# A change to a kernel

A Trainium2 kernel in raw Bass. Each change is traced through the code before it is run; then its result is given, and at the end why.

## The inputs

The reference program's inputs, by name, type and shape:

~~~text
L0_attn_x: float32 [8, 512, 128]
L0_attn_W_DKV: float32 [128, 32]
L0_attn_W_UK: float32 [32, 128]
L0_attn_W_UV: float32 [32, 128]
L0_attn_W_UQ: float32 [128, 128]
L0_attn_W_O: float32 [128, 128]
L0_ffn_U1: float32 [128, 32]
L0_ffn_V1: float32 [32, 512]
L0_ffn_b1: float32 [512]
L0_ffn_U2: float32 [512, 32]
L0_ffn_V2: float32 [32, 128]
L0_ffn_b2: float32 [128]
L1_attn_W_A: float32 [128, 128]
L1_attn_W_B: float32 [128, 128]
L1_attn_W_C: float32 [128, 128]
L1_ffn_w_gate: int32 [384, 128]
L1_ffn_w_up: int32 [384, 128]
L1_ffn_w_down: int32 [128, 384]
~~~

## The kernel

This version passes the check below. Parts that the changes do not touch are left out, as marked.

~~~python
from contextlib import ExitStack
import concourse.bass as bass
from concourse import mybir
F32 = mybir.dt.float32
BF16 = mybir.dt.bfloat16
I32 = mybir.dt.int32
ALU = mybir.AluOpType
ACT = mybir.ActivationFunctionType
AX_X = mybir.AxisListType.X
P = 128
SEQ = 512
BLK = SEQ // P
HEADS, HD = 16, 8
HPQ = 4
QUADS = HEADS // HPQ
LAT = 32
RANK = 32
TERMS = 6
# ... lines 19 to 24 left out
EPS_NORM = 1e-12
POWER_ITERS = 10
CH = 16
DEQUANT = 1.0 / 127.0
def bass_postln_stack(nc, x_in, w_dkv, w_uk, w_uv, w_uq, w_o, u1, v1, b1, u2, v2, b2,
                      w_a, w_b, w_c, w_gate, w_up, w_down, out):
    B = x_in.shape[0]
    FF = v1.shape[1]
    FC = FF // P
    HID = w_gate.shape[0]
    HC = HID // P
    NQ = B * QUADS
    NG = B * SEQ // P // 4
    NB = B * SEQ // CH // P
    SCALE = 1.0 / HD ** 0.5
    TILES = [(j, h, 1, P * (BLK - j)) for j in (0, 1) for h in range(4)]
    TILES += [(2, 0, 2, 2 * P), (2, 2, 2, 2 * P), (3, 0, 4, P)]
    NT = len(TILES)
    P_OFF = [0]
# ... lines 44 to 47 left out
    with ExitStack() as ctx:
        def sb(name, shape, dt=F32):
            return ctx.enter_context(nc.sbuf_tensor(name, shape, dt))
        def sem(name):
            return ctx.enter_context(nc.semaphore(name))
        bank_s1 = ctx.enter_context(nc.psum_tensor("bank_s1", [P, 3, 512], F32))
        bank_s2 = ctx.enter_context(nc.psum_tensor("bank_s2", [P, 3, 512], F32))
        bank_ctx = ctx.enter_context(nc.psum_tensor("bank_ctx", [P, 512], F32))
        bank_misc = ctx.enter_context(nc.psum_tensor("bank_misc", [P, 512], F32))
        misc_bf = bank_misc[:, :].bitcast(BF16)
        ident = sb("ident", [P, P])
        ident_bf = sb("ident_bf", [P, P], BF16)
        causal = sb("causal", [P, P], BF16)
        ones = sb("ones", [P, P])
        wuq_sb = sb("wuq_sb", [P, P])
        wdkv_sb = sb("wdkv_sb", [P, LAT])
        wuk_pad = sb("wuk_pad", [P, 4, P])
        wuv_pad = sb("wuv_pad", [P, 4, P])
        wo_sb = sb("wo_sb", [P, P])
        u1_sb = sb("u1_sb", [P, RANK])
        v1_pad = sb("v1_pad", [P, 4, FF])
        b1_sb = sb("b1_sb", [P, FC])
        u2_sb = sb("u2_sb", [P, FC, RANK])
        v2_pad = sb("v2_pad", [P, 4, P])
        b2_row = sb("b2_row", [1, 4 * P])
        w_nat = sb("w_nat", [P, 3, P])
        w_tr = sb("w_tr", [P, 3, P])
        wi = sb("wi", [P, 3 * HC, P], I32)
        wf = sb("wf", [P, 3 * HC, P])
        wT = sb("wT", [P, 3 * HC, P])
        u_vec = sb("u_vec", [P, 3])
# ... lines 79 to 87 stand in the diff
        latT = sb("latT", [P, P])
# ... lines 89 to 102 left out
        xtok = sb("xtok", [P, NB, CH, P])
# ... lines 104 to 113 left out
        rstd = sb("rstd", [P, 4])
# ... lines 115 to 122 stand in the diff
        o2 = 2 * HC * 512
        hid2T = flat[:, 0:o2].rearrange("p (a c n) -> p a c n", a=2, c=HC)
# ... lines 125 to 130 stand in the diff
        s_rowi = sem("filler_rows_written")
        s_pset = sem("pool_constants_set")
        s_vset = sem("value_buffers_set")
        s_x = sem("x_loaded")
        s_xtok = sem("xtok_loaded")
        s_wi = sem("weights_dequantized")
        s_ident = sem("identities_set")
# ... lines 138 to 150 stand in the diff
        s_hi = sem("high_parts_ready")
# ... lines 152 to 169 left out
        s_res = sem("residual_ready")
# ... lines 171 to 180 left out
        s_gelu = sem("gelu_done")
# ... lines 182 to 191 stand in the diff
        s_cya = sem("carry_level_added")
# ... lines 193 to 197 left out
        s_sil = sem("silu_done")
# ... lines 199 to 210 stand in the diff
            if r == 0 and b + 1 < B:
                uses.append(("K", 7))
            if r == 1 and b + 1 < B:
                uses.append(("V", 7))
            if r == 2 and b + 2 < B:
                uses.append(("X", 7))
# ... lines 217 to 223 stand in the diff
        PER_LOOP = misc_base[17] - misc_base[9]
        LOOPS = (NQ - 8) // 8
        class Period:
            def __init__(self, base, it=None):
                self.base, self.it = base, it
                self.uses = [name for name, _ in misc_uses(base)]
                self.slots = {}
                for name, s in misc_uses(base):
                    self.slots.setdefault(s, []).append(name)
            def k(self, per, plus=0):
                static = self.base * per + plus
                return static if self.it is None else self.it * (8 * per) + static
# ... lines 236 to 241 stand in the diff
            def last_static(self):
                return self.base
# ... lines 244 to 257 left out
        x_tok_dram = x_in.rearrange("b t d -> (b t) d").rearrange("(g p l) d -> g p l d", p=P, l=CH)
        out_dram = out.rearrange("b t d -> (b t) d").rearrange("(g p l) d -> g p l d", p=P, l=CH)
        groups = [(j // 2, j % 2) for j in range(NG)]
        def ln_index(which, j):
            if which == 1:
                return 0 if j == 0 else 2 * j - 1
            return 2 * j + 2 if j + 1 < NG else 2 * j + 1
        LN_D1 = 2 * NG
# ... lines 266 to 273 left out
        WEIGHT_DMAS = 0
        SD = 16 * TERMS
        @block.sync
        def _(sp):
            def load(dst, src):
# ... lines 279 to 308 stand in the diff
                    sp.dma_start(q_rows[seq_par, :, r, :], filler[:, 0, :]).then_inc(s_rowi, 16)
                    sp.dma_start(k_rows[seq_par, :, r, :], filler[:, 1, :]).then_inc(s_rowi, 16)
            def load_x(batch, uses):
                sp.wait_ge(s_mf, uses)
                sp.dma_start(x_nat[:, :, :], x_dram[batch]).then_inc(s_x, 16)
# ... lines 314 to 323 left out
            def load_quad(slot, seq_par, quad, written):
# ... lines 325 to 329 left out
                sp.dma_start(k_ring[0:ROWS + 2, slot, :, :],
                             k_rows[seq_par, heads].rearrange("h r n -> r h n")).then_inc(s_qk[slot], 16)
            def place_max(slot, use):
                sp.wait_ge(s_mr, use)
# ... lines 334 to 340 stand in the diff
            sp.wait_ge(s_rowi, 16 * 8)
            load_quad(0, 0, 0, SD)
# ... lines 343 to 349 stand in the diff
                r4, r8 = n.base % QUADS, n.base % 8
# ... lines 351 to 371 left out
            for j, (l4, g) in enumerate(groups):
                last_ln = LN_D1 + (2 * j + 2 if j + 1 < NG else 2 * j + 1)
                sp.wait_ge(s_ln, 4 * (last_ln + 1))
                sp.dma_start(out_dram[g][:, 4 * l4:4 * l4 + 4, :],
                             xtok[:, g, 4 * l4:4 * l4 + 4, :]).then_inc(s_out, 16)
# ... lines 377 to 391 stand in the diff
            nc.gpsimd.tensor_copy(ident_bf[:, :], ident[:, :]).then_inc(s_ident, 1)
            def value(v):
                return v if isinstance(v, int) else pool.to_reg(v)
            def split(which, use, count):
                use = value(use)
                pool.wait_ge(s_pset, 2)
                pool.wait_ge(s_mr, use)
                nc.gpsimd.tensor_copy(parts[:, which, 1, :], rest[:, which, :]).then_inc(s_mid, 1)
# ... lines 400 to 409 stand in the diff
                pool.wait_ge(s_exp, exps)
                blk = probs[:, n.base % 2, P_OFF[j]:P_OFF[j + 1]].rearrange("p (h c) -> p h c", h=HPQ)[:, :, 0:P]
                nc.gpsimd.affine_select(out=blk, in_=blk, compare_op=ALU.is_ge, fill=0.0, base=0,
                                        pattern=[[0, HPQ], [1, P]], channel_multiplier=-1).then_inc(s_msk, 1)
            def period(n):
                mask(n, 0)
                mask(n, 1)
                if "K" in n.uses:
                    pool.wait_ge(s_kw, n.b(SD, SD))
# ... lines 419 to 439 stand in the diff
            def copy_high(which, use, written):
                act.wait_ge(s_mf, use)
                if written is not None:
                    act.wait_ge(s_kw if which else s_qw, written)
                nc.scalar.activation(parts[:, which, 0, :], bank_misc[:, :], ACT.Copy).then_inc(s_hi, 1)
            def copy_latent(use):
                act.wait_ge(s_mf, use)
                nc.scalar.activation(latT[:, :], bank_misc[:, 0:P], ACT.Copy).then_inc(s_mr, 1)
            def copy_v(par, use):
                act.wait_ge(s_mf, use)
                nc.scalar.activation(v_aug[:, par, :, :, 0:HD],
                                     bank_misc[:, :].rearrange("p (k h d) -> p k h d", k=BLK, h=HEADS),
                                     ACT.Copy).then_inc(s_mr, 1)
            def copy_max_rows(use, placed):
                act.wait_ge(s_mf, use)
# ... lines 455 to 470 stand in the diff
            def period(n):
                r8 = n.base % 8
                for t, (j, h0, heads, cols) in enumerate(TILES):
                    act.wait_ge(s_s2, n.k(NT, t + 1))
                    dst = probs[:, n.base % 2, P_OFF[j] + h0 * cols:P_OFF[j] + (h0 + heads) * cols]
# ... lines 476 to 480 left out
                    for name in n.slots.get(t, []):
# ... lines 482 to 491 left out
                        elif name == "C":
                            copy_latent(n.misc("C"))
# ... lines 494 to 500 stand in the diff
                act.wait_ge(s_tp, tp_index(1, j) + 1)
# ... lines 502 to 505 left out
            def copy_low(j):
                act.wait_ge(s_u1, j + 1)
# ... lines 508 to 519 stand in the diff
                        act.wait_ge(s_u2, j - 1)
                    nc.scalar.activation(hidT[:, j % 2, c, :], bank_s2[:, (FC * j + c) % 3, :],
                                         ACT.Gelu_apprx_tanh, bias=b1_sb[:, c:c + 1]).then_inc(s_gelu, 1)
# ... lines 523 to 528 left out
                    act.wait_ge(s_v2, j)
# ... lines 530 to 547 stand in the diff
                    if i >= 2:
                        act.wait_ge(s_hid, i - 1)
# ... lines 550 to 561 stand in the diff
# ... lines 562 to 564 left out
# ... lines 565 to 606 stand in the diff
                if low_done is not None:
                    dve.wait_ge(s_low, low_done)
                nc.vector.tensor_tensor(rest[:, which, :], bank_misc[:, :], parts[:, which, 0, :],
                                        ALU.subtract).then_inc(s_mr, 1)
# ... lines 611 to 615 left out
            def negate_max(par, quad1):
                dve.wait_ge(s_max, quad1 * NT)
                nc.vector.tensor_scalar(neg_max[:, par, :, 0, :], row_max[:, par, :, :], -1.0, None,
                                        ALU.mult).then_inc(s_nhi, 1)
                dve.wait_ge(s_nhi, quad1)
# ... lines 621 to 632 stand in the diff
                dve.wait_ge(s_mf, use)
                v = bank_misc[:, :].rearrange("p (k h c) -> p k h c", k=BLK, h=HPQ)
# ... lines 635 to 640 left out
            def store_ctxT(use, dst):
                dve.wait_ge(s_mf, use)
                nc.vector.tensor_copy(dst, bank_misc[:, :]).then_inc(s_mr, 1)
            def period(n):
# ... lines 645 to 650 stand in the diff
                    for name in n.slots.get(t, []):
                        if name == "T1":
                            normalize_ctx((r4 - 1) % QUADS, n.misc("T1"), n.k(1))
                        elif name == "T3":
                            dst = ctxT[:, (n.base // QUADS - 1) * SEQ:(n.base // QUADS) * SEQ] if n.it is None \
                                else ctxT[:, bass.ds(n.b(SEQ, -SEQ), SEQ)]
                            store_ctxT(n.misc("T3"), dst)
                        elif name == "K":
# ... lines 659 to 664 stand in the diff
            ln_calls = [0]
            def layer_norm(ready, count, bank, l4, g, plus_mask):
# ... lines 667 to 686 left out
            for j in range(NG):
# ... lines 688 to 703 stand in the diff
                                      ).then_inc(s_h, 1)
            NC = SEQ // CH
# ... lines 706 to 717 left out
            for j in range(NG):
# ... lines 719 to 729 left out
                layer_norm(s_dn, j + 1, bank_s1[:, 1 + j % 2, :], *groups[j], None)
# ... lines 731 to 756 stand in the diff
            def project_x(use, loaded):
                use_misc(use)
                pe.wait_ge(s_x, loaded)
                for i in range(BLK):
                    last = tr(bank_misc[:, i * P:(i + 1) * P], x_nat[:, i, :], ident[:, :])
                last.then_inc(s_mf, 1)
            def project_q(use):
                use_misc(use)
                mm(bank_misc[:, :], wuq_sb[:, :], xT[:, :], start=True, stop=True).then_inc(s_mf, 1)
            def project_latent(use):
                use_misc(use)
                for i in range(BLK):
                    last = mm(bank_misc[32 * i:32 * i + 32, 0:P], wdkv_sb[:, :], xT[:, i * P:(i + 1) * P],
                              start=True, stop=True)
                last.then_inc(s_mf, 1)
            def project_k(use):
                use_misc(use)
                for i in range(BLK):
                    last = mm(bank_misc[:, i * P:(i + 1) * P], wuk_pad[:, i, :], latT[:, :], start=True, stop=True)
                last.then_inc(s_mf, 1)
            def project_v(use):
                use_misc(use)
                mm(bank_misc[:, :], latT[:, :], wuv_pad[:, :, :].rearrange("p i d -> p (i d)"),
                   start=True, stop=True).then_inc(s_mf, 1)
# ... lines 781 to 804 left out
            def pv_block(n, j, back):
# ... lines 806 to 815 left out
                for h in range(HPQ):
                    last = mm(bank_ctx[32 * h:32 * h + 32, j * P:SEQ],
                              v_aug[:, (base // QUADS) % 2, j, quad * HPQ + h, :], p_j[:, h, :],
                              start=(j == 0), stop=(j == BLK - 1))
                if j == BLK - 1:
# ... lines 821 to 827 stand in the diff
                return static if n.it is None else n.it * PER_LOOP + static
# ... lines 829 to 839 left out
            def transpose_max(par, use, ready):
                use_misc(use)
                pe.wait_ge(s_nm, ready)
                for i in range(BLK):
# ... lines 844 to 864 stand in the diff
# ... lines 865 to 869 left out
                    for name in n.slots.get(t, []):
# ... lines 871 to 882 left out
                        elif name == "Q":
# ... lines 884 to 889 stand in the diff
                        pv_block(n, 1, 0)
            run_periods(pe, period)
            end = Period(NQ - 1)
# ... lines 893 to 928 left out
            for j in range(NG):
# ... lines 930 to 956 left out
                if j >= 1:
                    pe.wait_ge(s_res, ln_index(2, j - 1) + 1)
                mm(bank_ctx[:, :], low2T[:, :], v2_pad[:, :, :].rearrange("p i d -> p (i d)"),
# ... lines 960 to 981 stand in the diff
# ... lines 982 to 985 left out
                last = mm(bank_s2[:, l % 3, 0:NB * P], w_tr[:, 1, :], x_l, start=True, stop=(l == 0))
                if l >= 1:
                    pe.wait_ge(s_h, l)
                    last = mm(bank_s2[:, l % 3, 0:NB * P], w_tr[:, 0, :],
# ... lines 990 to 1006 stand in the diff
                    mm(bank_s1[:, 0, i * P:(i + 1) * P], h_loc[:, l, g, :], w_tr[:, 2, :], start=True, stop=False)
                    last = mm(bank_s1[:, 0, i * P:(i + 1) * P],
# ... lines 1009 to 1050 left out
def kernel(**inputs):
# ... lines 1052 to 1057 left out
    for name in _INS:
        a = _np.ascontiguousarray(inputs[name])
        arrays[f"in_{name}_dram"] = a
        args.append(nc.dram_tensor(f"in_{name}_dram", a.shape, _mybir.dt.from_np(a.dtype), kind="ExternalInput").ap())
# ... lines 1062 to 1066 left out
~~~

## The check

Each version is built for the chip and then run in the instruction-level simulator with its race detector on. The run must end, and the outputs must be finite and agree with the reference within bounds. A version can fail by a data race, a semaphore race, a deadlock, NaN or inf, wrong values, a read of memory that it has not written, or a refusal by the build. The simulator fills memory that was never written with NaN and refuses most reads of bytes that still belong to an earlier tile.

## Change 1, to the kernel above

~~~diff
--- before.py
+++ after.py
@@ -79,9 +79,12 @@
         v_vec = sb("v_vec", [P, 3])
         raw = sb("raw", [P, 3])
         sq = sb("sq", [P, 3])
-        nrm = sb("nrm", [P, 3])
-        nrm_e = sb("nrm_e", [P, 3])
-        rnrm = sb("rnrm", [P, 3])
+        bits = sb("bits", [P, 3], I32)
+        root = sb("root", [P, 3], I32)
+        rootf = root[:, :].bitcast(F32)
+        mhalf = sb("mhalf", [P, 3])
+        t1 = sb("t1", [P, 3])
+        t2 = sb("t2", [P, 3])
         rsig = sb("rsig", [P, 3])
         x_nat = sb("x_nat", [P, BLK, P])
         xT = sb("xT", [P, SEQ])
@@ -115,8 +118,7 @@
         eps_col = sb("eps_col", [P, 1])
         h_loc = v_aug[:, :, :, :, :].rearrange("p a k h c -> p (a k h c)").rearrange(
             "p (l g c) -> p l g c", l=CH, g=NB)
-        pw = sb("pw", [P, 2, 2, P])
-        pwT16 = sb("pwT16", [P, 5, P])
+        pw = sb("pw", [P, 8, 2, P])
         capow = sb("capow", [P, CH, P])
         carry = sb("carry", [P, B, SEQ // CH])
         carry_in = sb("carry_in", [P, B, SEQ // CH])
@@ -125,6 +127,9 @@
         x3T = flat[:, o2:o2 + 1024].rearrange("p (a n) -> p a n", a=2)
         sil = flat[:, o2 + 1024:o2 + 2048].rearrange("p (a n) -> p a n", a=2)
         s_w = sem("weights_loaded")
+        s_wq = sem("query_latent_weights_loaded")
+        s_wkv = sem("key_value_weights_loaded")
+        s_wabc = sem("recurrence_weights_loaded")
         s_wpad = sem("weight_padding_zeroed")
         s_ring0 = sem("rings_zeroed")
         s_fill = sem("filler_rows_set")
@@ -138,13 +143,8 @@
         s_wtp = sem("weight_transposed")
         s_wtc = sem("weight_copied")
         s_eps = sem("eps_set")
-        s_mv = sem("matvec_done")
-        s_raw = sem("matvec_copied")
-        s_sq = sem("squares_ready")
-        s_ss = sem("square_sums_done")
-        s_nrm = sem("norms_ready")
+        s_u0 = sem("start_vector_set")
         s_nch = sem("norm_steps")
-        s_vec = sem("vectors_normalized")
         s_scaled = sem("matrices_scaled")
         s_mf = sem("misc_filled")
         s_mr = sem("misc_freed")
@@ -182,10 +182,6 @@
         s_u2 = sem("low2_done")
         s_u2c = sem("low2_copied")
         s_v2 = sem("mlp_done")
-        s_pp = sem("power_done")
-        s_pc = sem("power_copied")
-        s_ca = sem("capow_done")
-        s_cac = sem("capow_copied")
         s_st1 = sem("scan_step_done")
         s_h = sem("scan_step_copied")
         s_cy = sem("carry_level_done")
@@ -199,12 +195,32 @@
         s_hid = sem("hidden2_ready")
         s_dn = sem("down_done")
         s_out = sem("output_written")
+        N_HALF = 2 * POWER_ITERS + 1
+        SPEC_RES = {1: 0, 2: 1, 3: 2, 5: 3, 6: 4, 7: 5}
+        SPEC_PRE, SPEC_PER = 3, 6
+        NSTEP = 16
+        def spectral_at(n):
+            if n == 25:
+                return N_HALF
+            if 1 <= n <= 24 and n % 8 in SPEC_RES:
+                return SPEC_PRE + SPEC_PER * ((n - 1) // 8) + SPEC_RES[n % 8]
+            return None
+        LATE_USES = [("W0", 25, 8), ("W1", 26, 1), ("W2", 26, 8)]
+        LATE_USES += [(f"P{k}", 27 + k // 2, (1, 8)[k % 2]) for k in range(8)]
+        G_STEPS = {"G0": (0, 1, 27, 10), "G1": (1, 2, 28, 7), "G2": (2, 4, 29, 7), "G3": (4, 8, 30, 7),
+                   "G4": (8, 12, 31, 1), "G5": (12, 16, 31, 7)}
+        LATE_USES += [(name, g[2], g[3]) for name, g in G_STEPS.items()]
         def misc_uses(n):
             uses = []
             if n >= 1:
                 uses.append(("T1", 5))
             if n + 1 < NQ:
                 uses.append(("T2", 3))
+            if spectral_at(n) is not None:
+                uses += [("SA", 1), ("SB", 4)]
+            for name, period, slot in LATE_USES:
+                if period == n:
+                    uses.append((name, slot))
             b, r = divmod(n, QUADS)
             if r == 0 and b >= 1:
                 uses.append(("T3", 9))
@@ -217,7 +233,10 @@
             if r == 3 and b + 2 < B:
                 uses += [("Q", 7), ("C", 10)]
             return sorted(uses, key=lambda u: u[1])
-        PRE_USES = ["X", "Q", "C", "K", "V", "X", "Q", "C", "T2"]
+        PRE_USES = ["X", "Q", "C", "K", "V", "WT", "SA0", "SB0", "X", "Q", "C",
+                    "SA1", "SB1", "SA2", "SB2", "T2"]
+        U_X0, U_Q0, U_C0, U_K0, U_V0, U_WT, U_SA0, U_SB0, U_X1, U_Q1, U_C1, U_SA1, U_SB1, U_SA2, U_SB2, U_T2 = \
+            range(1, len(PRE_USES) + 1)
         misc_base = [len(PRE_USES)]
         for n in range(NQ):
             misc_base.append(misc_base[-1] + len(misc_uses(n)))
@@ -236,6 +255,10 @@
             def b(self, per, plus=0):
                 static = self.base // QUADS * per + plus
                 return static if self.it is None else self.it * (2 * per) + static
+            def half(self):
+                h = spectral_at(self.base)
+                return h, (lambda per, plus: h * per + plus if self.it is None
+                           else self.it * (SPEC_PER * per) + h * per + plus)
             def misc(self, name):
                 static = misc_base[self.base] + self.uses.index(name) + 1
                 return static if self.it is None else self.it * PER_LOOP + static
@@ -279,30 +302,16 @@
                 nonlocal WEIGHT_DMAS
                 sp.dma_start(dst, src).then_inc(s_w, 16)
                 WEIGHT_DMAS += 1
-            for n, w in enumerate((w_a, w_b, w_c)):
-                load(w_nat[:, n, :], w)
-            load(wuq_sb[:, :], w_uq)
-            load(wdkv_sb[:, :], w_dkv)
             sp.dma_start(x_nat[:, :, :], x_dram[0]).then_inc(s_x, 16)
-            sp.wait_ge(s_wpad, 1)
+            for dst, src in ((wuq_sb[:, :], w_uq), (wdkv_sb[:, :], w_dkv)):
+                sp.dma_start(dst, src).then_inc(s_wq, 16)
+            sp.wait_ge(s_wpad, 2)
             for j in range(4):
                 r = slice(32 * j, 32 * j + 32)
-                load(wuk_pad[r, j, :], w_uk)
-                load(wuv_pad[r, j, :], w_uv)
-                load(v1_pad[r, j, :], v1)
-                load(v2_pad[r, j, :], v2)
-            load(wo_sb[:, :], w_o)
-            load(u1_sb[:, :], u1)
-            load(u2_sb[:, :, :], u2.rearrange("(c p) r -> p c r", p=P))
-            with nc.allow_non_contiguous_dma(reason="512 biases, once"):
-                load(b1_sb[:, :], b1.rearrange("(c p) -> p c", p=P))
-            for i in range(4):
-                load(b2_row[:, i * P:(i + 1) * P], b2.rearrange("(a d) -> a d", a=1))
-            load(wi[:, 0:HC, :], w_gate.rearrange("(c p) d -> p c d", p=P))
-            load(wi[:, HC:2 * HC, :], w_up.rearrange("(c p) d -> p c d", p=P))
-            load(wi[:, 2 * HC:3 * HC, :], w_down.rearrange("d (c h) -> d c h", h=P))
-            for g in range(NB):
-                sp.dma_start(xtok[:, g, :, :], x_tok_dram[g]).then_inc(s_xtok, 16)
+                sp.dma_start(wuk_pad[r, j, :], w_uk).then_inc(s_wkv, 16)
+                sp.dma_start(wuv_pad[r, j, :], w_uv).then_inc(s_wkv, 16)
+            for n, w in enumerate((w_a, w_b, w_c)):
+                sp.dma_start(w_nat[:, n, :], w).then_inc(s_wabc, 16)
             sp.wait_ge(s_fill, 2)
             for seq_par in range(2):
                 for r in range(ROWS, ROWS + 2):
@@ -334,7 +343,7 @@
                 for part in range(2):
                     sp.dma_start(q_ring[ROWS + part:ROWS + part + 1, slot, :, :],
                                  max_rows[HPQ * part:HPQ * part + HPQ, :]).then_inc(s_mdma, 16)
-            load_x(1, 1)
+            load_x(1, U_X0)
             write_queries(0, 1)
             write_keys(0, 2)
             sp.wait_ge(s_ring0, 2)
@@ -343,7 +352,24 @@
             load_quad(1, 0, 1, SD)
             load_quad(2, 0, 2, SD)
             write_queries(1, 3)
-            place_max(0, 9)
+            sp.wait_ge(s_wpad, 4)
+            for j in range(4):
+                r = slice(32 * j, 32 * j + 32)
+                load(v1_pad[r, j, :], v1)
+                load(v2_pad[r, j, :], v2)
+            load(wo_sb[:, :], w_o)
+            load(u1_sb[:, :], u1)
+            load(u2_sb[:, :, :], u2.rearrange("(c p) r -> p c r", p=P))
+            with nc.allow_non_contiguous_dma(reason="512 biases, once"):
+                load(b1_sb[:, :], b1.rearrange("(c p) -> p c", p=P))
+            for i in range(4):
+                load(b2_row[:, i * P:(i + 1) * P], b2.rearrange("(a d) -> a d", a=1))
+            load(wi[:, 0:HC, :], w_gate.rearrange("(c p) d -> p c d", p=P))
+            load(wi[:, HC:2 * HC, :], w_up.rearrange("(c p) d -> p c d", p=P))
+            load(wi[:, 2 * HC:3 * HC, :], w_down.rearrange("d (c h) -> d c h", h=P))
+            for g in range(NB):
+                sp.dma_start(xtok[:, g, :, :], x_tok_dram[g]).then_inc(s_xtok, 16)
+            place_max(0, U_T2)
             def value(v):
                 return v if isinstance(v, int) else sp.to_reg(v)
             def period(n):
@@ -377,15 +403,14 @@
             sp.wait_ge(s_out, 16 * NG)
         @block.gpsimd
         def _(pool):
-            nc.gpsimd.memset(wuk_pad[:, :, :], 0.0)
-            nc.gpsimd.memset(wuv_pad[:, :, :], 0.0)
-            nc.gpsimd.memset(v2_pad[:, :, :], 0.0)
-            nc.gpsimd.memset(v1_pad[:, :, :], 0.0).then_inc(s_wpad, 1)
             nc.gpsimd.memset(ones[:, :], 1.0).then_inc(s_pset, 1)
+            pool.wait_ge(s_pset, 1)
+            nc.gpsimd.affine_select(out=ident[:, :], in_=ones[:, :], compare_op=ALU.is_equal, fill=0.0,
+                                    base=0, pattern=[[1, P]], channel_multiplier=-1).then_inc(s_ident, 1)
+            nc.gpsimd.memset(wuk_pad[:, :, :], 0.0).then_inc(s_wpad, 1)
+            nc.gpsimd.memset(wuv_pad[:, :, :], 0.0).then_inc(s_wpad, 1)
             nc.gpsimd.memset(causal[:, :], 0.0).then_inc(s_pset, 1)
             pool.wait_ge(s_pset, 2)
-            nc.gpsimd.affine_select(out=ident[:, :], in_=ones[:, :], compare_op=ALU.is_equal, fill=0.0,
-                                    base=0, pattern=[[1, P]], channel_multiplier=-1).then_inc(s_ident, 1)
             nc.gpsimd.affine_select(out=causal[:, :], in_=causal[:, :], compare_op=ALU.is_ge, fill=MASKED,
                                     base=0, pattern=[[-1, P]], channel_multiplier=1).then_inc(s_ident, 1)
             pool.wait_ge(s_ident, 1)
@@ -400,10 +425,12 @@
                 pool.wait_ge(s_mid, count)
                 nc.gpsimd.tensor_tensor(parts[:, which, 2, :], rest[:, which, :], parts[:, which, 1, :],
                                         ALU.subtract).then_inc(s_low, 1)
-            split(0, 2, 1)
-            split(1, 4, 2)
+            split(0, U_Q0, 1)
+            split(1, U_K0, 2)
+            nc.gpsimd.memset(v2_pad[:, :, :], 0.0).then_inc(s_wpad, 1)
+            nc.gpsimd.memset(v1_pad[:, :, :], 0.0).then_inc(s_wpad, 1)
             pool.wait_ge(s_qw, SD)
-            split(0, 7, 3)
+            split(0, U_Q1, 3)
             def mask(n, j):
                 exps = value(n.k(NT, (4, 8, 10, 11)[j]))
                 pool.wait_ge(s_pset, 2)
@@ -419,21 +446,15 @@
                     split(1, n.misc("K"), n.b(2, 4))
                 mask(n, 2)
                 mask(n, 3)
+                if n.base == 0:
+                    pool.wait_ge(s_w, 16 * WEIGHT_DMAS)
+                    nc.gpsimd.tensor_scalar(wf[:, :, :], wi[:, :, :], DEQUANT, None, ALU.mult).then_inc(s_wi, 1)
                 if "Q" in n.uses:
                     pool.wait_ge(s_qw, n.b(SD, 2 * SD))
                     split(0, n.misc("Q"), n.b(2, 5))
             run_periods(pool, period)
         @block.scalar
         def _(act):
-            def spectral_half(count):
-                act.wait_ge(s_mv, count)
-                nc.scalar.activation(sq[:, :], bank_ctx[:, 0:3], ACT.Square).then_inc(s_sq, 1)
-                act.wait_ge(s_ss, count)
-                nc.scalar.activation(nrm[:, :], bank_s2[:, 0, 0:3], ACT.Sqrt).then_inc(s_nrm, 1)
-            with act.Fori(0, POWER_ITERS) as it:
-                spectral_half(it * 2 + 1)
-                spectral_half(it * 2 + 2)
-            spectral_half(2 * POWER_ITERS + 1)
             def copy_x(use):
                 act.wait_ge(s_mf, use)
                 nc.scalar.activation(xT[:, :], bank_misc[:, :], ACT.Copy).then_inc(s_mr, 1)
@@ -455,16 +476,16 @@
                 if placed is not None:
                     act.wait_ge(s_mdma, placed)
                 nc.scalar.activation(max_rows[:, :], misc_bf[0:2 * HPQ, 0:SEQ], ACT.Copy).then_inc(s_mr, 1)
+            copy_x(U_X0)
+            copy_high(0, U_Q0, None)
+            copy_latent(U_C0)
+            copy_high(1, U_K0, None)
             act.wait_ge(s_vset, 2)
-            copy_x(1)
-            copy_high(0, 2, None)
-            copy_latent(3)
-            copy_high(1, 4, None)
-            copy_v(0, 5)
-            copy_x(6)
-            copy_high(0, 7, SD)
-            copy_latent(8)
-            copy_max_rows(9, None)
+            copy_v(0, U_V0)
+            copy_x(U_X1)
+            copy_high(0, U_Q1, SD)
+            copy_latent(U_C1)
+            copy_max_rows(U_T2, None)
             def copy_ctx(count):
                 act.wait_ge(s_pv, count)
                 nc.scalar.activation(ctx_sb[:, :], bank_ctx[:, :], ACT.Copy).then_inc(s_cx, 1)
@@ -494,7 +515,7 @@
             run_periods(act, period)
             copy_ctx(NQ)
             act.wait_ge(s_eps, 1)
-            def root(k):
+            def ln_root(k):
                 act.wait_ge(s_mvr, 4 * (k + 1))
                 nc.scalar.activation(std[:, :], mv[:, :, 1], ACT.Sqrt, bias=eps_col[:, :]).then_inc(s_std, 1)
             def copy_t1(j):
@@ -508,12 +529,12 @@
                 if j >= 2:
                     act.wait_ge(s_v1, 4 * (j - 1))
                 nc.scalar.activation(lowT[:, j % 2, :], bank_s1[:, 1, 0:P], ACT.Copy).then_inc(s_u1c, 1)
-            root(0)
+            ln_root(0)
             copy_t1(0)
             copy_low(0)
             for j in range(NG):
                 if j + 1 < NG:
-                    root(ln_index(1, j + 1))
+                    ln_root(ln_index(1, j + 1))
                 for c in range(FC):
                     act.wait_ge(s_v1, FC * j + c + 1)
                     if j >= 2 and c == 0:
@@ -530,18 +551,18 @@
                 nc.scalar.activation(low2T[:, :], bank_s1[:, 2, 0:P], ACT.Copy).then_inc(s_u2c, 1)
                 if j + 1 < NG:
                     copy_low(j + 1)
-                root(ln_index(2, j))
+                ln_root(ln_index(2, j))
             copy_x2T(act, nc.scalar, NG - 1)
             def copy_x3(j):
                 act.wait_ge(s_tp2, j + 1)
                 if j >= 2:
                     act.wait_ge(s_gu, 2 * HC * (j - 1))
                 nc.scalar.activation(x3T[:, j % 2, :], bank_misc[:, :], ACT.Copy).then_inc(s_tc2, 1)
-            root(LN_D1)
+            ln_root(LN_D1)
             copy_x3(0)
             for j in range(NG):
                 if j + 1 < NG:
-                    root(LN_D1 + 1 + 2 * j)
+                    ln_root(LN_D1 + 1 + 2 * j)
                 for c in range(HC):
                     i = HC * j + c
                     act.wait_ge(s_gu, 2 * i + 1)
@@ -550,12 +571,12 @@
                     nc.scalar.activation(sil[:, i % 2, :], bank_s2[:, i % 2, :], ACT.Silu).then_inc(s_sil, 1)
                 if j + 1 < NG:
                     copy_x3(j + 1)
-                    root(LN_D1 + 2 + 2 * j)
+                    ln_root(LN_D1 + 2 + 2 * j)
                 else:
-                    root(LN_D1 + 1 + 2 * j)
+                    ln_root(LN_D1 + 1 + 2 * j)
         @block.vector
         def _(dve):
-            nc.vector.memset(u_vec[:, :], 1.0 / P ** 0.5).then_inc(s_vec, 1)
+            nc.vector.memset(u_vec[:, :], 1.0 / P ** 0.5).then_inc(s_u0, 1)
             nc.vector.memset(eps_col[:, :], EPS_LN).then_inc(s_eps, 1)
             nc.vector.memset(q_ring[:, :, :, :], 0.0).then_inc(s_ring0, 1)
             nc.vector.memset(k_ring[:, :, :, :], 0.0).then_inc(s_ring0, 1)
@@ -565,42 +586,85 @@
             nc.vector.memset(carry_in[:, :, 0:1], 0.0).then_inc(s_ci, 1)
             dve.wait_ge(s_vset, 1)
             nc.vector.memset(v_aug[:, :, :, :, HD:HD + 1], 1.0).then_inc(s_vset, 1)
-            dve.wait_ge(s_w, 16 * WEIGHT_DMAS)
-            nc.vector.tensor_scalar(wf[:, :, :], wi[:, :, :], DEQUANT, None, ALU.mult).then_inc(s_wi, 1)
-            dve.wait_ge(s_wtp, 3)
-            nc.vector.tensor_copy(w_tr[:, :, :], bank_misc[:, 0:3 * P].rearrange("p (i c) -> p i c", i=3)
-                                  ).then_inc(s_wtc, 1)
-            for first in range(0, 3 * HC, 4):
-                some = min(4, 3 * HC - first)
-                dve.wait_ge(s_wtp, 3 + first + some)
-                nc.vector.tensor_copy(wT[:, first:first + some, :],
-                                      bank_s1[:, first // 4, 0:some * P].rearrange("p (i c) -> p i c", i=some)
-                                      ).then_inc(s_wtc, 1)
-            def spectral_half(count, dst):
-                dve.wait_ge(s_sq, count)
-                nc.vector.tensor_copy(raw[:, :], bank_ctx[:, 0:3]).then_inc(s_raw, 1)
-                dve.wait_ge(s_nrm, count)
-                nc.vector.tensor_scalar(nrm_e[:, :], nrm[:, :], EPS_NORM, None, ALU.add).then_inc(s_nch, 1)
-                dve.wait_ge(s_nch, count * 2 - 1)
-                nc.vector.reciprocal(rnrm[:, :], nrm_e[:, :]).then_inc(s_nch, 1)
-                dve.wait_ge(s_nch, count * 2)
-                dve.wait_ge(s_raw, count)
-                nc.vector.tensor_tensor(dst, raw[:, :], rnrm[:, :], ALU.mult).then_inc(s_vec, 1)
-            with dve.Fori(0, POWER_ITERS) as it:
-                spectral_half(it * 2 + 1, v_vec[:, :])
-                spectral_half(it * 2 + 2, u_vec[:, :])
-            n_half = 2 * POWER_ITERS + 1
-            spectral_half(n_half, v_vec[:, :])
-            dve.wait_ge(s_mv, n_half + 1)
-            nc.vector.tensor_tensor(sq[:, :], bank_ctx[:, 0:3], u_vec[:, :], ALU.mult).then_inc(s_sq, 1)
-            dve.wait_ge(s_ss, n_half + 1)
-            nc.vector.reciprocal(rsig[:, :], bank_s2[:, 0, 0:3]).then_inc(s_nch, 1)
-            dve.wait_ge(s_nch, 2 * n_half + 1)
-            for i in range(3):
-                nc.vector.tensor_scalar(w_nat[:, i, :], w_nat[:, i, :], rsig[:, i:i + 1], None,
-                                        ALU.mult).then_inc(s_scaled, 1)
-                nc.vector.tensor_scalar(w_tr[:, i, :], w_tr[:, i, :], rsig[:, i:i + 1], None,
-                                        ALU.mult).then_inc(s_scaled, 1)
+            def spectral_steps(even, use_a, use_b, k):
+                dst = v_vec if even else u_vec
+                def copy_product():
+                    dve.wait_ge(s_mf, use_a)
+                    nc.vector.tensor_copy(raw[:, :], bank_misc[:, 0:3]).then_inc(s_mr, 1)
+                def square():
+                    dve.wait_ge(s_mr, use_a)
+                    nc.vector.tensor_tensor(sq[:, :], raw[:, :], raw[:, :], ALU.mult).then_inc(s_nch, 1)
+                def halve_bits():
+                    dve.wait_ge(s_mf, use_b)
+                    nc.vector.tensor_scalar(bits[:, :], bank_misc[:, 0:3].bitcast(I32), 1, None,
+                                            ALU.logical_shift_right).then_inc(s_nch, 1)
+                def minus_half():
+                    nc.vector.tensor_scalar(mhalf[:, :], bank_misc[:, 0:3], -0.5, None, ALU.mult).then_inc(s_mr, 1)
+                def first_guess():
+                    dve.wait_ge(s_nch, k(2))
+                    nc.vector.tensor_scalar(root[:, :], bits[:, :], -1.0, float(0x5F3759DF), ALU.mult,
+                                            ALU.add).then_inc(s_nch, 1)
+                def newton(i):
+                    def first():
+                        dve.wait_ge(s_nch, k(3 + 3 * i))
+                        if i == 0:
+                            dve.wait_ge(s_mr, use_b)
+                        nc.vector.tensor_tensor(t1[:, :], rootf, mhalf[:, :], ALU.mult).then_inc(s_nch, 1)
+                    def second():
+                        dve.wait_ge(s_nch, k(4 + 3 * i))
+                        nc.vector.tensor_tensor(t2[:, :], t1[:, :], rootf, ALU.mult).then_inc(s_nch, 1)
+                    def third():
+                        dve.wait_ge(s_nch, k(5 + 3 * i))
+                        nc.vector.scalar_tensor_tensor(out=rootf, in0=t2[:, :], scalar=1.5, in1=rootf,
+                                                       op0=ALU.add, op1=ALU.mult).then_inc(s_nch, 1)
+                    return [first, second, third]
+                def minus_half_norm():
+                    dve.wait_ge(s_nch, k(12))
+                    nc.vector.tensor_tensor(t1[:, :], rootf, mhalf[:, :], ALU.mult).then_inc(s_nch, 1)
+                def norm_eps():
+                    dve.wait_ge(s_nch, k(13))
+                    nc.vector.tensor_scalar(t2[:, :], t1[:, :], -2.0, EPS_NORM, ALU.mult, ALU.add).then_inc(s_nch, 1)
+                def invert():
+                    dve.wait_ge(s_nch, k(14))
+                    nc.vector.reciprocal(t1[:, :], t2[:, :]).then_inc(s_nch, 1)
+                def scale():
+                    dve.wait_ge(s_nch, k(15))
+                    nc.vector.tensor_tensor(dst[:, :], raw[:, :], t1[:, :], ALU.mult).then_inc(s_nch, 1)
+                n1, n2, n3 = newton(0), newton(1), newton(2)
+                return {2: [copy_product], 3: [square], 5: [halve_bits, minus_half], 6: [first_guess, n1[0]],
+                        7: n1[1:], 8: n2, 9: n3, 10: [minus_half_norm, norm_eps, invert, scale]}
+            def pre_spectral(h, use_a, use_b):
+                return spectral_steps(h % 2 == 0, use_a, use_b, lambda i: NSTEP * h + i)
+            def sigma_steps(use_a, use_b):
+                def copy_product():
+                    dve.wait_ge(s_mf, use_a)
+                    nc.vector.tensor_copy(raw[:, :], bank_misc[:, 0:3]).then_inc(s_mr, 1)
+                def product():
+                    dve.wait_ge(s_mr, use_a)
+                    nc.vector.tensor_tensor(sq[:, :], raw[:, :], u_vec[:, :], ALU.mult).then_inc(s_nch, 1)
+                def invert():
+                    dve.wait_ge(s_mf, use_b)
+                    nc.vector.reciprocal(rsig[:, :], bank_misc[:, 0:3]).then_inc(s_mr, 1)
+                return {2: [copy_product], 3: [product], 5: [invert]}
+            def scale_matrices(use_b):
+                dve.wait_ge(s_mr, use_b)
+                for i in range(3):
+                    for w in (w_nat, w_tr):
+                        nc.vector.tensor_scalar(w[:, i, :], w[:, i, :], rsig[:, i:i + 1], None,
+                                                ALU.mult).then_inc(s_scaled, 1)
+            def late_copy(name, use):
+                dve.wait_ge(s_mf, use)
+                k = int(name[1])
+                if name[0] == "W":
+                    first, some = 4 * k, min(4, 3 * HC - 4 * k)
+                    dst, cols = wT[:, first:first + some, :], some
+                elif name[0] == "P":
+                    dst, cols = pw[:, k, :, :], 2
+                else:
+                    first, end, _, _ = G_STEPS[name]
+                    dst, cols = capow[:, first:end, :], end - first
+                nc.vector.tensor_copy(dst, bank_misc[:, 0:cols * P].rearrange("p (i c) -> p i c", i=cols)
+                                      ).then_inc(s_mr, 1)
             def subtract_high(which, use, count, low_done):
                 dve.wait_ge(s_mf, use)
                 dve.wait_ge(s_hi, count)
@@ -621,12 +685,21 @@
                 nc.vector.scalar_tensor_tensor(out=neg_max[:, par, :, 1, :], in0=row_max[:, par, :, :],
                                                scalar=-1.0, in1=neg_max[:, par, :, 0, :],
                                                op0=ALU.mult, op1=ALU.subtract).then_inc(s_nm, 1)
-            subtract_high(0, 2, 1, None)
-            subtract_high(1, 4, 2, None)
-            subtract_high(0, 7, 3, 1)
+            subtract_high(0, U_Q0, 1, None)
+            subtract_high(1, U_K0, 2, None)
+            dve.wait_ge(s_mf, U_WT)
+            nc.vector.tensor_copy(w_tr[:, :, :], bank_misc[:, 0:3 * P].rearrange("p (i c) -> p i c", i=3)
+                                  ).then_inc(s_mr, 1)
+            for steps in pre_spectral(0, U_SA0, U_SB0).values():
+                for step in steps:
+                    step()
+            subtract_high(0, U_Q1, 3, 1)
             for q in range(2):
+                steps = pre_spectral(q + 1, (U_SA1, U_SA2)[q], (U_SB1, U_SB2)[q])
                 for t in range(NT):
                     reduce_tile(q * NT + t + 1, q, t, TILES[t])
+                    for step in steps.get(t, []):
+                        step()
                 if q == 0:
                     negate_max(0, 1)
             def normalize_ctx(quad, use, quads_done):
@@ -645,6 +718,14 @@
                 r4 = n.base % QUADS
                 if n.base + 1 < NQ:
                     negate_max((n.base + 1) % 2, n.k(1, 2))
+                steps = {}
+                h, at = n.half()
+                if h == N_HALF:
+                    steps = sigma_steps(n.misc("SA"), n.misc("SB"))
+                elif h is not None:
+                    steps = spectral_steps(h % 2 == 0, n.misc("SA"), n.misc("SB"), lambda i: at(NSTEP, i))
+                if n.base == 26:
+                    scale_matrices(Period(25).misc("SB"))
                 for t in range(NT):
                     if n.base + 2 < NQ:
                         reduce_tile(n.k(NT, 2 * NT + t + 1), n.base % 2, t, TILES[t])
@@ -659,6 +740,10 @@
                             subtract_high(1, n.misc("K"), n.b(2, 4), n.b(2, 2))
                         elif name == "Q":
                             subtract_high(0, n.misc("Q"), n.b(2, 5), n.b(2, 3))
+                        elif name[0] in "WPG":
+                            late_copy(name, n.misc(name))
+                    for step in steps.get(t, []):
+                        step()
             run_periods(dve, period)
             normalize_ctx(QUADS - 1, misc_base[-1] + 1, NQ)
             store_ctxT(misc_base[-1] + 2, ctxT[:, (B - 1) * SEQ:B * SEQ])
@@ -688,16 +773,6 @@
                 if j + 1 < NG:
                     layer_norm(s_y, j + 2, bank_s1[:, 0, :], *groups[j + 1], None)
                 layer_norm(s_v2, j + 1, bank_ctx[:, :], *groups[j], None)
-            for i in range(8):
-                dve.wait_ge(s_pp, i + 1)
-                if i < 7:
-                    nc.vector.tensor_copy(pw[:, i % 2, :, :], bank_s1[:, 0, 0:2 * P].rearrange("p (a c) -> p a c", a=2)
-                                          ).then_inc(s_pc, 1)
-                if i >= 3:
-                    nc.vector.tensor_copy(pwT16[:, i - 3, :], bank_s1[:, 0, P:2 * P]).then_inc(s_pc, 1)
-            for l in range(CH):
-                dve.wait_ge(s_ca, l + 1)
-                nc.vector.tensor_copy(capow[:, l, :], bank_s1[:, 1 + l % 2, 0:P]).then_inc(s_cac, 1)
             for l in range(CH):
                 dve.wait_ge(s_st1, l + 1)
                 nc.vector.tensor_copy(h_loc[:, l, :, :], bank_s2[:, l % 3, 0:2 * P].rearrange("p (g c) -> p g c", g=NB)
@@ -731,26 +806,6 @@
         @block.tensor
         def _(pe):
             mm, tr = nc.tensor.matmul, nc.tensor.transpose
-            pe.wait_ge(s_ident, 3)
-            pe.wait_ge(s_w, 16 * WEIGHT_DMAS)
-            for i in range(3):
-                tr(bank_misc[:, i * P:(i + 1) * P], w_nat[:, i, :], ident[:, :]).then_inc(s_wtp, 1)
-            pe.wait_ge(s_wi, 1)
-            for i in range(3 * HC):
-                tr(bank_s1[:, i // 4, (i % 4) * P:(i % 4 + 1) * P], wf[:, i, :], ident[:, :]).then_inc(s_wtp, 1)
-            def spectral_half(count, w, vec):
-                pe.wait_ge(s_vec, count)
-                for i in range(3):
-                    last = mm(bank_ctx[:, i:i + 1], w[:, i, :], vec[:, i:i + 1], start=True, stop=True)
-                last.then_inc(s_mv, 1)
-                pe.wait_ge(s_sq, count)
-                mm(bank_s2[:, 0, 0:3], ones[:, :], sq[:, :], start=True, stop=True).then_inc(s_ss, 1)
-            pe.wait_ge(s_wtc, 1 + -(-3 * HC // 4))
-            with pe.Fori(0, POWER_ITERS) as it:
-                spectral_half(it * 2 + 1, w_nat, u_vec)
-                spectral_half(it * 2 + 2, w_tr, v_vec)
-            spectral_half(2 * POWER_ITERS + 1, w_nat, u_vec)
-            spectral_half(2 * POWER_ITERS + 2, w_tr, v_vec)
             def use_misc(count):
                 if not (isinstance(count, int) and count == 1):
                     pe.wait_ge(s_mr, count - 1)
@@ -821,7 +876,7 @@
                     last.then_inc(s_pv, 1)
             def v_use(n):
                 if n.base == 0:
-                    return 5
+                    return U_V0
                 m = n.base - QUADS + 1
                 assert m >= 1 or n.it is None
                 static = misc_base[m] + [name for name, _ in misc_uses(m)].index("V") + 1
@@ -844,21 +899,71 @@
                     last = tr(misc_bf[0:2 * HPQ, i * P:(i + 1) * P],
                               neg_max[:, par, BLK - 1 - i, :, :].rearrange("p a h -> p (a h)"), ident_bf[:, :])
                 last.then_inc(s_mf, 1)
-            project_x(1, 16)
-            project_q(2)
-            project_latent(3)
-            project_k(4)
-            project_v(5)
-            project_x(6, 32)
-            project_q(7)
-            project_latent(8)
+            def spectral_product(even, use, ready):
+                use_misc(use)
+                if ready is not None:
+                    pe.wait_ge(s_nch, ready)
+                w, vec = (w_nat, u_vec) if even else (w_tr, v_vec)
+                for i in range(3):
+                    last = mm(bank_misc[:, i:i + 1], w[:, i, :], vec[:, i:i + 1], start=True, stop=True)
+                last.then_inc(s_mf, 1)
+            def spectral_sum(use, ready):
+                use_misc(use)
+                pe.wait_ge(s_nch, ready)
+                mm(bank_misc[:, 0:3], ones[:, :], sq[:, :], start=True, stop=True).then_inc(s_mf, 1)
+            def late_use(name, use):
+                use_misc(use)
+                k = int(name[1])
+                if name[0] == "W":
+                    pe.wait_ge(s_wi, 1)
+                    for i in range(4 * k, min(4 * k + 4, 3 * HC)):
+                        last = tr(bank_misc[:, (i - 4 * k) * P:(i - 4 * k + 1) * P], wf[:, i, :], ident[:, :])
+                elif name[0] == "P":
+                    pe.wait_ge(s_scaled, 6)
+                    m, mT = (w_nat[:, 0, :], w_tr[:, 0, :]) if k == 0 else (pw[:, k - 1, 0, :], pw[:, k - 1, 1, :])
+                    mm(bank_misc[:, 0:P], mT, m, start=True, stop=True)
+                    last = mm(bank_misc[:, P:2 * P], m, mT, start=True, stop=True)
+                else:
+                    first, end, _, _ = G_STEPS[name]
+                    src, m = {"G0": (w_tr[:, 2, :], w_nat[:, 0, :]), "G1": (capow[:, 0, :], w_nat[:, 0, :]),
+                              "G2": (capow[:, 0:2, :], pw[:, 0, 0, :]), "G3": (capow[:, 0:4, :], pw[:, 1, 0, :]),
+                              "G4": (capow[:, 0:4, :], pw[:, 2, 0, :]), "G5": (capow[:, 4:8, :], pw[:, 2, 0, :])}[name]
+                    if end - first > 1:
+                        src = src.rearrange("p i c -> p (i c)")
+                    last = mm(bank_misc[:, 0:(end - first) * P], m, src, start=True, stop=True)
+                last.then_inc(s_mf, 1)
+            pe.wait_ge(s_ident, 1)
+            project_x(U_X0, 16)
+            pe.wait_ge(s_wq, 32)
+            project_q(U_Q0)
+            project_latent(U_C0)
+            pe.wait_ge(s_wkv, 16 * 8)
+            project_k(U_K0)
+            project_v(U_V0)
+            pe.wait_ge(s_wabc, 48)
+            use_misc(U_WT)
+            for i in range(3):
+                last = tr(bank_misc[:, i * P:(i + 1) * P], w_nat[:, i, :], ident[:, :])
+            last.then_inc(s_mf, 1)
+            pe.wait_ge(s_u0, 1)
+            spectral_product(True, U_SA0, None)
+            spectral_sum(U_SB0, 1)
+            project_x(U_X1, 32)
+            project_q(U_Q1)
+            project_latent(U_C1)
+            pe.wait_ge(s_ident, 3)
             for q in range(2):
                 for t in range(NT):
                     k = q * NT + freed_before(t)
                     s1_tile(q, t, k if k > 0 else None, 32)
-            transpose_max(0, 9, 1)
+                    if t == 1:
+                        spectral_product(q == 1, (U_SA1, U_SA2)[q], NSTEP * (q + 1))
+                    if t == 4:
+                        spectral_sum((U_SB1, U_SB2)[q], NSTEP * (q + 1) + 1)
+            transpose_max(0, U_T2, 1)
             def period(n):
                 slot = n.base % RING
+                h, at = n.half()
                 for t in range(NT):
                     k = freed_before(t)
                     s2_tile(slot, t, n.k(NT, k) if n.base * NT + k > 0 else None, n.k(32, 32))
@@ -884,6 +989,12 @@
                             project_q(n.misc("Q"))
                         elif name == "C":
                             project_latent(n.misc("C"))
+                        elif name == "SA":
+                            spectral_product(h % 2 == 0, n.misc("SA"), at(NSTEP, 0))
+                        elif name == "SB":
+                            spectral_sum(n.misc("SB"), at(NSTEP, 1))
+                        elif name[0] in "WPG":
+                            late_use(name, n.misc(name))
                     if t == 7:
                         pv_block(n, 0, 0)
                     if t == 10:
@@ -960,22 +1071,6 @@
                    start=True, stop=False)
                 mm(bank_ctx[:, :], ones[0:1, :], b2_row[:, :], start=False, stop=True).then_inc(s_v2, 1)
             transpose_x(2, NG - 1)
-            pe.wait_ge(s_scaled, 6)
-            pe.wait_ge(s_res, LN_D1)
-            copies = 0
-            for i in range(8):
-                m, mT = (w_nat[:, 0, :], w_tr[:, 0, :]) if i == 0 else (pw[:, (i - 1) % 2, 0, :], pw[:, (i - 1) % 2, 1, :])
-                if i >= 1:
-                    copies += 1 if i - 1 < 7 else 0
-                    copies += 1 if i - 1 >= 3 else 0
-                    pe.wait_ge(s_pc, copies)
-                mm(bank_s1[:, 0, 0:P], mT, m, start=True, stop=True)
-                mm(bank_s1[:, 0, P:2 * P], m, mT, start=True, stop=True).then_inc(s_pp, 1)
-            for l in range(CH):
-                if l >= 1:
-                    pe.wait_ge(s_cac, l)
-                mm(bank_s1[:, 1 + l % 2, 0:P], w_nat[:, 0, :], w_tr[:, 2, :] if l == 0 else capow[:, l - 1, :],
-                   start=True, stop=True).then_inc(s_ca, 1)
             pe.wait_ge(s_tc, 2 * NG)
             for l in range(CH):
                 if l >= 3:
@@ -990,17 +1085,17 @@
                               h_loc[:, l - 1, :, :].rearrange("p g c -> p (g c)"), start=False, stop=True)
                 last.then_inc(s_st1, 1)
             NC = SEQ // CH
-            pe.wait_ge(s_pc, 12)
             for k in range(5):
                 d = 1 << k
                 pe.wait_ge(s_cya, k + 1)
-                mm(bank_misc[:, 0:B * (NC - d)].rearrange("p (b c) -> p b c", b=B), pwT16[:, k, :],
+                mm(bank_misc[:, 0:B * (NC - d)].rearrange("p (b c) -> p b c", b=B), pw[:, 3 + k, 1, :],
                    carry[:, :, 0:NC - d], start=True, stop=True).then_inc(s_cy, 1)
             pe.wait_ge(s_ci, 2)
-            pe.wait_ge(s_cac, CH)
             def recur_out(j):
                 l4, g = groups[j]
-                if j >= 1:
+                if j == 0:
+                    pe.wait_ge(s_res, LN_D1)
+                else:
                     pe.wait_ge(s_res, LN_D1 + (0 if j == 1 else 2 * (j - 1) - 1) + 1)
                 for i in range(4):
                     l = 4 * l4 + i
~~~

### Trace

1. Hunks in order.
- Buffers: `nrm`, `nrm_e`, `rnrm` go; `bits`, `root` (I32), `rootf`, `mhalf`, `t1`, `t2` come. `pw` becomes [P,8,2,P] and `pwT16` goes.
- Semaphores: `s_wq`, `s_wkv`, `s_wabc`, `s_u0` are new; the matvec, power and capow ones go.
- Schedule: `spectral_at`, `LATE_USES`, and SA at slot 1 and SB at slot 4 in `misc_uses`. `PRE_USES` grows to 16. `Period.half` is new.
- SP: weight loads are split and reordered, and the late ones sit before `place_max`.
- Pool: memsets are reordered, and the dequantization moves into period 0.
- ACT: the spectral loop goes, copies are renumbered, and `root(k)` becomes `ln_root`.
- DVE: `spectral_steps`, `sigma_steps`, `scale_matrices`, `late_copy`, and their calls in the prologue and in `period`.
- PE: `spectral_product`, `spectral_sum`, `late_use`; the opening block and the power/capow block go; the carry matmul reads `pw[:, 3 + k, 1, :]`.

2. Does `s_nch` advance by 16 in each half? Square 1, halve_bits 2, first_guess 3, Newton 4-6, 7-9, 10-12, then 13, 14, 15 and scale 16. The waits k(2), k(3), k(4), k(5), ..., k(12) to k(15) each name the preceding increment. `NSTEP = 16` agrees. PE waits 16h before the product and 16h+1 before the sum, which are the previous scale and this square. The sigma pass has h=21, so PE waits 336 and 337, which match.

3. Arithmetic. `mhalf` = -x/2, t2 = -x y²/2, and rootf = (t2+1.5)y is Newton for 1/sqrt(x). Then t1·(-2) = x·y = the norm, plus EPS. The first guess runs in fp32, so the magic constant rounds by at most tens of units in the last bits, which three Newton rounds absorb. The shift reads PSUM as int32 at element alignment and writes int32 SBUF, which is legal on VectorE.

4. `halve_bits` reads bank_misc but increments `s_nch`, while `minus_half` increments `s_mr`. Can PE overwrite the bank before the first read ends? The Trainium skill's PSUM page states that the VectorE queue is strict FIFO, and its VectorE section says an unheld next op can start earlier, so completion order is not spelled out there. Both ops read the same three columns at the same partitions, and the shift precedes the multiply. This stays a small doubt.

5. Prologue, PE against DVE. Uses are X0=1, Q0=2, C0=3, K0=4, V0=5, WT=6, SA0=7, SB0=8, X1=9, Q1=10, C1=11, SA1=12, SB1=13, SA2=14, SB2=15, T2=16.
DVE runs subtract Q0, subtract K0, the WT copy (inc of use 6), then half 0: copy_product frees 7 and minus_half frees 8. ACT frees 9, DVE frees 10 and ACT frees 11.
For q=0, PE issues SA1 after tile 1 and SB1 after tile 4. DVE frees 12 at t=2 and 13 at t=5, with nothing from a later use in between. The same holds for q=1. ACT then frees 16. No cycle is visible here.

6. Inputs in the prologue. `ident` is covered by `s_ident` 1, wuq/wdkv by `s_wq` 32, the pads by `s_wkv` 128 (8 DMAs), w_nat by `s_wabc` 48, and u_vec by `s_u0`. The memsets of wuk_pad and wuv_pad come before the DMAs by `s_wpad` 2, and v1/v2 by 4. `w_tr` is written before use 6 is freed, and SA1 comes later. `ones` precedes `ident`, since Pool waits `s_pset` 1.

7. SP and Pool. SP's wait for `s_wpad` 4 needs the Pool memsets after split 2, which wait only for Q0 and K0. `wi` is loaded on `s_w`, and Pool waits `16 * WEIGHT_DMAS` in period 0. SP issues those loads without waiting for period 0, so this closes.

8. Now the steady periods. Period 0: `spectral_at(0)` is None, so no steps exist. Period 1: 1 % 8 = 1, so h = 3. `misc_uses(1)` gives SA at 1, T2 at 3, SB at 4, T1 at 5 and V at 7. Period 0 holds T2 and K (slot 7), so `misc_base[1]` = 16+2 = 18, and SA=19, T2=20, SB=21, T1=22, V=23.

9. Which DVE instruction frees use 21? `5: [halve_bits, minus_half]`, where `minus_half` carries `.then_inc(s_mr, 1)`, so it is freed in DVE's t=5. In what order does t=5 run? The body is `for name in n.slots.get(t, [])` first, and `for step in steps.get(t, [])` after it. At t=5 the slots hold T1, so `normalize_ctx(..., n.misc("T1"), ...)` comes before `minus_half`.

10. `normalize_ctx` begins with `dve.wait_ge(s_mf, use)`, here `s_mf >= 22`. The 22nd `s_mf` increment is PE's T1 fill. Its body is left out, but every printed fill starts with `use_misc(count)`, which is `pe.wait_ge(s_mr, count - 1)`, here `s_mr >= 21`. The 21st increment is `minus_half`, queued on DVE behind the wait for 22. The cycle is: DVE waits for PE's T1, PE waits for SB to be freed, and SB is freed by the later DVE instruction.

11. Could another increment break it? `s_mr` gets one increment per use: SA by copy_product at t=2, T2 by ACT, SB only by minus_half. No other engine frees SB. The use numbers follow the sorted order, so T1 cannot come before SB. Were the hidden T1 fill to skip its wait, it would overwrite the sums in bank_misc while DVE still has to read them, but the numbering and all printed fills point to the wait.

12. T2 by contrast: PE at slot 3 waits for 19, freed at DVE t=2, so that pair closes. Only SB against T1 collides, and it recurs in every period with a spectral half (2, 3, 5, ...) and in period 25 for sigma, where `invert` sits in t=5 too.

13. Remaining places. `capow` groups: G0 0, G1 1, G2 2-3, G3 4-7, G4 8-11, G5 12-15, with powers 1, 1, 2, 4, 8, 8, using pw[0]=A², pw[1]=A⁴, pw[2]=A⁸. G3 (period 30, slot 7) reads pw[1] from P1 in period 27, which is fine. The carry matmul starts from pw[3]=A¹⁶, which is correct. `run_periods` is not printed, but period 1 has these steps whichever way it is emitted. SBUF grows by about 3.5 KiB, and the total cannot be formed.

14. Weighing. The doubt of step 4 is at most possible. The cycle of steps 9-10 is met in period 1 on every schedule, before any output is written. The forecast is that the engines stop waiting on each other in period 1.

Verdict before the run: it deadlocks (chance of passing: 4 in 100).

### Result

The version deadlocked.

~~~text
DeadlockException: Deadlock detected!
simulate(): machine quiescent with 8 timeline(s) still parked — deadlock:
  Core 0: ACT waits for PE, PE waits for ACT.
  The program has branches, so an instruction said to be still to come may never run.
  Core 0: ACT is stuck at I-846 (Activation, kernel.py:497): s2_tiles_done (Sem137) is 17 and must be >= 18. PE I-4305 (Matmult, kernel.py:857) adds 1 on each pass of its loop, and PE is stuck in that loop at I-4413; 164 more instructions would add to it.
  Core 0: PE is stuck at I-4413 (RegisterAlu, just before kernel.py:888): misc_freed (Sem121) is 20 and must be >= 21. ACT I-834 (Activation, kernel.py:478) adds 1 on each pass of its loop, and ACT is stuck in that loop at I-846; 75 more instructions would add to it.
  Core 0: PL is stuck at I-458 (TensorScalarAffineSelect, kernel.py:439): exp_tiles_done (Sem138) is 17 and must be >= 19. ACT I-805 (Activation, kernel.py:497) adds 1 on each pass of its loop, and ACT is stuck in that loop at I-846; 164 more instructions would add to it.
  Core 0: DVE is stuck at I-2062 (Reciprocal, kernel.py:708): misc_filled (Sem120) is 21 and must be >= 22. PE I-4353 (Matmult, kernel.py:908) adds 1 on each pass of its loop, and PE is stuck in that loop at I-4413; 75 more instructions would add to it.
  Core 0: SP is stuck at I-200 (EventSemaphore, just before kernel.py:337): s2_tiles_done (Sem137) is 17 and must be >= 22. PE I-4305 (Matmu
~~~

## Trying a fix

Steps 9 and 10 found this: DVE, in `normalize_ctx`, has `misc_filled` 21 of 22, and PE has `misc_freed` 20 of 21. A repair can run the `t=5` steps before T1's wait; moving the step loop keeps each step's slot and serves `invert` in period 25.

~~~diff
--- before.py
+++ after.py
@@ -730,4 +730,6 @@
                     if n.base + 2 < NQ:
                         reduce_tile(n.k(NT, 2 * NT + t + 1), n.base % 2, t, TILES[t])
+                    for step in steps.get(t, []):
+                        step()
                     for name in n.slots.get(t, []):
                         if name == "T1":
@@ -743,6 +745,4 @@
                         elif name[0] in "WPG":
                             late_copy(name, n.misc(name))
-                    for step in steps.get(t, []):
-                        step()
             run_periods(dve, period)
             normalize_ctx(QUADS - 1, misc_base[-1] + 1, NQ)
~~~

PE queues SB in slot 4, before T1 in slot 5, so `halve_bits` and `minus_half` can finish and free the bank before DVE waits for T1. The steps at 7, 9 and 10 touch no misc use, so their new order adds no cycle. No count or buffer changes. The late matrix powers, the integer first guess and left-out code have not yet been checked by a finished run, which is the main remaining risk. Chance of passing: 88 in 100.

The patched version passed the check.

The run confirms that the reordered loop removes the cycle; the patched version was not run on a chip. The patch cures the fault, with no part of the change undone. At t=5 `normalize_ctx` now queues behind the freeing steps, and at t=7 of the periods with both a spectral half and Q, such as 3, 7 and 11, Q's `subtract_high` queues behind Newton steps. The printed prologue needs no like repair.

## Why change 1 failed

The rule is in the code: a misc use is filled only after the use before it is freed, because `use_misc` does `pe.wait_ge(s_mr, count - 1)`. An in-order engine that is the one to free a use must therefore free it before it waits for any later fill. Before the change, DVE's `period` had no separate step loop to free a use after the slot uses. The waits do not depend on timing, so a chip would likely hang as well (not run).

The trace in hindsight. Steps 8 to 10 decided it. Step 10 rested on T1's fill, in left-out lines, and the message settles that it does wait.

Step 7, "which wait only for Q0 and K0", is false: `split` also waits for `s_pset` 2 and for `s_mid`, harmlessly, as Pool itself raises both. Step 14, "the engines stop waiting on each other", says the reverse of the finding: they stop because they wait on each other.

Step 4's doubt about `halve_bits` stands in the patched version too. That pass shows no objection by the simulator and settles nothing about the chip.

To carry over. When new uses of a shared bank are inserted into a numbered fill and free sequence, check on every in-order engine that each use it has to free is freed before the engine waits for the fill of any later use.
